# A change to a kernel

A Trainium2 kernel in raw Bass. Each change is traced through the code before it is run; then its result is given, and at the end why.

## The reference

~~~python
import numpy as np
import jax
import jax.numpy as jnp
def _softmax(x, axis=-1):
    return jax.nn.softmax(x, axis=axis)
def _gelu(x):
    return jax.nn.gelu(x, approximate=True)
def _silu(x):
    return jax.nn.silu(x)
def _sigmoid(x):
    return jax.nn.sigmoid(x)
def _layernorm(x, axis=-1, eps=1e-05):
    m = jnp.mean(x, axis=axis, keepdims=True)
    v = jnp.var(x, axis=axis, keepdims=True)
    return (x - m) / jnp.sqrt(v + eps)
def _scatter_add(tgt, idx, src, axis=0):
    return tgt.at[idx].add(src)
def _segment_sum(src, seg, n):
    return jax.ops.segment_sum(src, seg, n)
kernel_name = 'mk_adj_preln_d1_adj_r2_539ac5'
def setup_inputs(seed: int=0):
    np.random.seed(seed)
    _w = jnp.asarray
    def _rec_inputs():
        import jax
        import jax.numpy as jnp
        _gk = jax.random.key(seed)
        x = -0.0002928 + 1 * jax.random.normal(jax.random.fold_in(_gk, 1), (4096, 256), jnp.float32)
        _a = jax.random.bernoulli(jax.random.fold_in(_gk, 2), 0.00390625, (4096, 4096))
        adj = _a.astype(jnp.int32)
        return (x, adj)
    x, adj = _rec_inputs()
    def _L0_gnn_setup():
        import jax, jax.numpy as jnp
        import numpy as np
        N = 4096
        IN_F = 256
        OUT_F = 256
        ALPHA = 0.2
        NEG_INF = -9000000000000000.0
        key = jax.random.key(seed)
        k1, k2, k3, k4, k5 = jax.random.split(key, 5)
        x = jax.random.normal(k1, (N, IN_F), dtype=jnp.float32)
        adj = jax.random.randint(k2, (N, N), 0, 2, dtype=jnp.int32)
        W = jax.random.normal(k3, (OUT_F, IN_F), dtype=jnp.float32) / np.sqrt(IN_F)
        a1 = jax.random.normal(k4, (OUT_F,), dtype=jnp.float32) / np.sqrt(2 * OUT_F)
        a2 = jax.random.normal(k5, (OUT_F,), dtype=jnp.float32) / np.sqrt(2 * OUT_F)
        return {'x': x, 'adj': adj, 'W': W, 'a1': a1, 'a2': a2}
    _L0_gnn_all = _L0_gnn_setup()
    _L0_gnn_in = {k: v for k, v in _L0_gnn_all.items() if k in ('W', 'a1', 'a2')}
    del _L0_gnn_all
    return {'x': x, 'adj': adj, 'L0_gnn_W': _L0_gnn_in['W'], 'L0_gnn_a1': _L0_gnn_in['a1'], 'L0_gnn_a2': _L0_gnn_in['a2']}
def reference(x, adj, L0_gnn_W, L0_gnn_a1, L0_gnn_a2):
    import jax
    import jax.numpy as jnp
    def _L0_gnn_ref(x, adj, W, a1, a2):
        import jax, jax.numpy as jnp
        import numpy as np
        N = 4096
        IN_F = 256
        OUT_F = 256
        ALPHA = 0.2
        NEG_INF = -9000000000000000.0
        h = x @ W.T
        src = h @ a1
        dst = h @ a2
        e = jax.nn.leaky_relu(src[:, None] + dst[None, :], negative_slope=ALPHA)
        e = jnp.where(adj == 0, jnp.float32(NEG_INF), e)
        attention = jax.nn.softmax(e, axis=1)
        h_prime = attention @ h
        return h_prime
    h = jnp.maximum(_layernorm(x, axis=-1), 0.0)
    x = x + _L0_gnn_ref(h, adj, L0_gnn_W, L0_gnn_a1, L0_gnn_a2)
    return x
_drawn_inputs = setup_inputs
def setup_inputs(seed=0):
    import zlib
    import numpy as np
    out = dict(_drawn_inputs(seed))
    spreads = {}
    factors = {'L0_gnn_a1': 4.192}
    for name, (base, spread) in spreads.items():
        noise = np.random.default_rng([zlib.crc32(name.encode()), seed]).standard_normal(out[name].shape)
        drawn = base * np.exp(spread * noise) if base else spread * noise
        out[name] = jnp.asarray(drawn.astype(out[name].dtype))
    for name, factor in factors.items():
        out[name] = (out[name] * factor).astype(out[name].dtype)
    return out
~~~

## The kernel

This version passes the check below. Parts that the changes do not touch are left out, as marked.

~~~python
import concourse.bass as bass
from concourse import mybir
from contextlib import ExitStack
import math
def gat_layer(nc, x, adj, adj_t, w, w_t, a1, a2, out):
    fp32, fp16, u32 = mybir.dt.float32, mybir.dt.float16, mybir.dt.uint32
    ALU, ACT, AX = mybir.AluOpType, mybir.ActivationFunctionType, mybir.AxisListType
    P = 128
    N, F = x.shape
    T = N // P
    KC = F // P
    FW = F + 2
    FD = F + 1
    FP = F + 32
    EPS = 1e-5
    W_PARTS = (slice(0, F), slice(F, FW))
    RB = 8
    NG = T // RB
    WG = RB * P
    HALF = RB // 2
    U = 8
    Q = T // U
    R = 4
    AHEAD = 2
    LATE = 4
    CLOSING = 3
    ROWS_TOGETHER = ((0, 2), (2, 4), (4, 6), (6, 7), (7, 8))
    SOON = T - LATE
    BUSY_START, BUSY_SUMS = 1, 1
    XB = 4
    CT = 512 // P
    CW = CT * P
    PARTS = {0: ((0, 2), (2, 4), (4, 6), (6, 8)), 1: ((0, 4), (4, 8))}
    LOW_PARTS = {0: ((0, 4), (4, 8)), 1: ((0, 4), (4, 8))}
    X_CHUNKS = [(0, 2), (2, 4)] + [(a, a + XB) for a in range(XB, T, XB)]
    BATCHES = [(0, 2), (2, 4), (4, 8), (8, 12), (12, 18), (18, 24), (24, 32)]
    BATCH_OF = {t: m for m, (a, b) in enumerate(BATCHES) for t in range(a, b)}
    BY_VECTOR = [26]
    BY_SCALAR = [0, 1] + list(range(4, 14, 2)) + [15, 19, 21, 23, 24, 25, 29]
    BY_GPSIMD = [2] + list(range(3, 15, 2)) + [14, 16, 17, 18, 20, 22, 27, 28, 30, 31]
    HIGH_BY_VECTOR = []
    HIGH_BY_SCALAR = [2, 6] + list(range(14, T, 2))
    HIGH_BY_GPSIMD = [0, 4, 8, 10, 12]
    SHIFTED = [0, 2, 3, 4, 5, 6]
    KEPT_BY_VECTOR = []
    KEPT_BY_SCALAR = list(range(0, T))
    RN = 8
    RT = 8
    HN_UP = 2.0 ** 11
    W_UP = 2.0 ** 15
    P_UP = 2.0 ** 15
    H_DOWN = 2.0 ** -15
    ONE_UP = 2.0 ** 14
    DEN_LOW = 2.0 ** -6 * P_UP * ONE_UP
    DEN_TINY = 1e-30
    NEG_INF = -9e15
    SLOPE = 0.2
    GC = 4
    D_MARGIN = 1.05 * 2.0 ** 20
    H_UP = HN_UP * W_UP * H_DOWN
    NORM_TINY = 1e-36
    ctx = ExitStack()
    with ctx:
        def sb(name, shape, dt=fp32):
            return ctx.enter_context(nc.sbuf_tensor(name, shape, dt))
        def sem(name):
            return ctx.enter_context(nc.semaphore(name))
        x_sb = sb("x_sb", [P, T, F])
# ... lines 69 to 73 left out
        p_hi = sb("p_hi", [P, R, WG], fp16)
        p_lo = sb("p_lo", [P, R, WG], fp16)
        rows_sb = sb("rows_sb", [P, RB, FD])
# ... lines 77 to 95 left out
        den_scale = sb("den_scale", [P, 1])
# ... lines 97 to 118 left out
        den = sb("den", [P, T])
        inv_den = sb("inv_den", [P, T])
        c_turned = sb("c_turned", [T, P])
        den_least = sb("den_least", [P, 1])
        den_low = sb("den_low", [P, 1])
        den_is_low = sb("den_is_low", [P, 1])
# ... lines 125 to 131 left out
        c_flat = nc.dram_tensor("c_flat", [T, P], fp32, kind="Internal").ap()
        ps = ctx.enter_context(nc.psum_tensor("ps", [P, 8, 512], fp32))
# ... lines 134 to 136 left out
        TB = len(banks_t)
        LAST_IN_BANK_D_TURNED = max(t for t in range(T) if t % TB == TB - 1)
# ... lines 139 to 143 left out
        def in_halves(kept_w):
            return kept_w[:, :, 0:F].rearrange("p c (o n) -> p c o n", o=KC)
# ... lines 146 to 159 left out
        dve_step = sem("dve_step")
# ... lines 161 to 190 left out
        v_hi_gpsimd = sem("v_hi_gpsimd")
        h_kept_vector = sem("h_kept_vector")
        d_most_ready = sem("d_most_ready")
        d_all_spread = sem("d_all_spread")
        d_top_ready = sem("d_top_ready")
        d_early_ready = sem("d_early_ready")
        d_safe_ready = sem("d_safe_ready")
        c_exp_ready = sem("c_exp_ready")
        c_col_ready = sem("c_col_ready")
        s_spread = sem("s_spread")
        gp_ready = sem("gp_ready")
        v_lo_ready = sem("v_lo_ready")
        v_ones_ready = sem("v_ones_ready")
        weights_ready = sem("weights_ready")
        p_hi_ready = sem("p_hi_ready")
        p_lo_ready = sem("p_lo_ready")
        slot_free = sem("slot_free")
        rows_done = sem("rows_done")
        rows_kept = sem("rows_kept")
        den_ready = sem("den_ready")
        inv_den_ready = sem("inv_den_ready")
        out_ready = sem("out_ready")
        last_stored = sem("last_stored")
        rows_free = sem("rows_free")
        c_blocks_ready = sem("c_blocks_ready")
        c_flat_stored = sem("c_flat_stored")
        c_row_loaded = sem("c_row_loaded")
        out_stored = [sem(f"out_stored{k}") for k in range(RB)]
        low_ready = sem("low_ready")
        low_counted = sem("low_counted")
        plain_known = sem("plain_known")
        d_col_ready = sem("d_col_ready")
        d_col_turned = sem("d_col_turned")
        d_row_kept = sem("d_row_kept")
        d_flat_stored = sem("d_flat_stored")
        d_row_loaded = sem("d_row_loaded")
        stores_complete = sem("stores_complete")
# ... lines 228 to 243 left out
        out_v = out.rearrange("(t p) f -> p t f", p=P)
        edges = adj_t.bitcast(u32)
        def turned(part, t):
            ring = hnt_hi if part == "hi" else hnt_lo
            return ring[:, :, t % RT * P:(t % RT + 1) * P]
        def parts_of(table, t, m):
            k0, k1 = table[t][m]
            return slice(k0 * P, k1 * P), m == len(table[t]) - 1, m + 1
        def high_part_of(t):
            for tiles_of, ready in ((HIGH_BY_VECTOR, v_hi_vector), (HIGH_BY_SCALAR, v_hi_scalar),
                                    (HIGH_BY_GPSIMD, v_hi_gpsimd)):
                if t in tiles_of:
                    return ready, tiles_of.index(t) + 1
        def kept(t):
            for tiles_of, ready in ((KEPT_BY_VECTOR, h_kept_vector), (KEPT_BY_SCALAR, h_kept)):
                if t in tiles_of:
                    return ready, tiles_of.index(t) + 1
        def all_kept(engine):
            engine.wait_ge(h_kept, len(KEPT_BY_SCALAR))
            if KEPT_BY_VECTOR:
                engine.wait_ge(h_kept_vector, len(KEPT_BY_VECTOR))
        def in_chunks(bank):
            return ps[:, bank, 0:F].rearrange("p (c n) -> p c n", c=KC)
        block = ctx.enter_context(nc.Block())
        @block.sync
        def _(sp):
            sp.dma_start(w_nat[:], w_v).then_inc(w_nat_loaded, 16)
            for m, (t0, t1) in enumerate(X_CHUNKS):
                sp.dma_start(x_sb[:, t0:t1, :], x_v[:, t0:t1, :]).then_inc(x_loaded[m], 16)
            def load_edges(u, t, g):
                sp.dma_start(adj_sb[:, u % R, :], edges[bass.ds(t * P, P), bass.ds(g * WG, WG)])\
                  .then_inc(adj_loaded[u % R], 16)
            def load_tiles(g, q, first):
                for u in range(U):
                    if u >= R or not first:
                        sp.wait_ge(weights_ready, g * T + q * U + (u - R + 1))
                    load_edges(u, q * U + u, g)
            load_tiles(0, 0, True)
            def load_c(g):
                sp.dma_start(c_row[:, g * WG:(g + 1) * WG],
                             c_flat.rearrange("t p -> (t p)")[g * WG:(g + 1) * WG].partition_broadcast(P))\
                  .then_inc(c_row_loaded, 16)
            load_tiles(0, 1, False)
            sp.wait_ge(c_flat_stored, 16 * (P // T))
            for g in range(1, NG):
                load_c(g)
                if 1 + g < Q:
                    load_tiles(0, 1 + g, False)
            with sp.Fori(1, NG) as g:
                with sp.Fori(0, Q) as q:
                    load_tiles(g, q, False)
            for k in range(RB):
                sp.wait_ge(out_ready, (NG - 1) * RB + k + 1)
                sp.dma_start(out_v[:, (NG - 1) * RB + k, :], rows_sb[:, k, 0:F]).then_inc(last_stored, 16)
            sp.wait_ge(plain_known, 1)
            needed = sp.value_load(plain_needed[0:1, 0:1], min_val=0, max_val=1)
            with sp.If(needed > 0):
                sp.wait_ge(last_stored, 16 * RB)
                sp.sem_inc(stores_complete, 1)
                sp.wait_ge(d_row_kept, 1)
                sp.dma_start(c_flat, c_turned[:]).then_inc(d_flat_stored, 16)
                sp.wait_ge(d_flat_stored, 16)
                sp.dma_start(d_row[:], c_flat.rearrange("t p -> (t p)").partition_broadcast(P)).then_inc(d_row_loaded, 16)
                with sp.Fori(0, T) as b:
                    sp.dma_start(adj_rows, adj.bitcast(u32)[bass.ds(b * P, P), :]).then_inc(adj_rows_loaded, 16)
                    sp.wait_ge(block_out_ready, b + 1)
                    sp.dma_start(out_v[:, bass.ds(b, 1), :], rows_sb[:, 0:1, 0:F]).then_inc(block_stored, 16)
                    sp.wait_ge(block_stored, b * 16 + 16)
                    sp.sem_inc(blocks_finished, 1)
            sp.wait_ge(last_stored, 16 * RB)
        @block.gpsimd
        def _(pool):
            nc.gpsimd.memset(ones[:], 1.0).then_inc(consts_ready, 1)
            nc.gpsimd.memset(eps_sb[:], EPS / HN_UP ** 2).then_inc(consts_ready, 1)
            pool.wait_ge(consts_ready, 2)
            nc.gpsimd.affine_select(out=ident[:], in_=ones[:], compare_op=ALU.is_equal, fill=0.0,
                                    base=0, pattern=[[-1, P]], channel_multiplier=1).then_inc(consts_ready, 1)
            nc.gpsimd.memset(norm_tiny[:], NORM_TINY).then_inc(norm_tiny_ready, 1)
            pool.sem_inc(rows_free, RB)
            nc.gpsimd.memset(v_sb[:, :, 0, F:FD], ONE_UP).then_inc(v_ones_ready, 1)
            def normalise(t):
                pool.wait_ge(rstd_ready, BATCH_OF[t] + 1)
                if t >= RN:
                    pool.wait_ge(hn_turned, t - RN + 1)
                nc.gpsimd.tensor_scalar(hn_sb[:, t % RN, :], x_sb[:, t, :], moments[:, t, 0:1], rstd[:, t:t + 1],
                                        ALU.subtract, ALU.mult).then_inc(hn_gpsimd_ready, 1)
            def value_hi(t):
                pool.wait_ge(*kept(t + 1))
                nc.gpsimd.tensor_copy(v_sb[:, t:t + 2, 0, 0:F], h_sb[:, t:t + 2, 0:F]).then_inc(v_hi_gpsimd, 1)
            pool.wait_ge(norms_ready, 1)
            nc.gpsimd.tensor_scalar(wa_norm[:], norms[:, 0:1], norms[:, 1:2], W_UP ** 2, ALU.mult, ALU.mult)\
                .then_inc(pool_step, 1)
            pool.wait_ge(pool_step, 1)
            for n, factor in enumerate((-0.8, 0.8, -0.8 * H_DOWN)):
                nc.gpsimd.tensor_scalar(exp_scale[:, n:n + 1], wa_norm[:], factor / H_UP, None, ALU.mult)\
                    .then_inc(scales_ready, 1)
            pool.wait_ge(w_scale_ready, 1)
            nc.gpsimd.tensor_scalar(den_scale[:], w_scale[:, 0:1], H_UP / ONE_UP / W_UP, None, ALU.mult)\
                .then_inc(scales_ready, 1)
# ... lines 343 to 347 left out
            normalise(7)
            pool.wait_ge(wa_hi_ready, 1)
            nc.gpsimd.tensor_copy(w2_hi[:], w_hi[:, :, F + 1:FW].to_broadcast([P, KC, P])).then_inc(w2_ready, 1)
            normalise(9)
            normalise(11)
# ... lines 353 to 361 left out
            value_hi(8)
            normalise(27)
            normalise(28)
            normalise(30)
            normalise(31)
            value_hi(10)
            value_hi(12)
            pool.wait_ge(c_blocks_ready, 1)
            for b in range(P // T):
                pool.dma_start(c_flat[:, b * T:(b + 1) * T], c_blocks[b * T:(b + 1) * T, :]).then_inc(c_flat_stored, 16)
            with pool.Fori(0, NG - 1) as g:
                for k in range(RB):
                    pool.wait_ge(out_ready, g * RB + (k + 1))
                    pool.dma_start(out_v[:, bass.ds(g * RB + k, 1), :], rows_sb[:, k:k + 1, 0:F])\
                        .then_inc(out_stored[k], 16)
                for k in range(RB):
                    pool.wait_ge(out_stored[k], g * 16 + 16)
                    pool.sem_inc(rows_free, 1)
        @block.scalar
        def _(act):
            def std_of(m):
                t0, t1 = BATCHES[m]
                act.wait_ge(moments_ready, t1)
                nc.scalar.activation(std[:, t0:t1], moments[:, t0:t1, 1], ACT.Sqrt,
                                     bias=eps_sb[:, 0:1], scale=HN_UP ** -2).then_inc(std_ready, 1)
            def keep_h(t):
                act.wait_ge(h_done, t + 1)
                nc.scalar.activation(h_sb[:, t, :], ps[:, bank_h + t % 2, 0:FW], ACT.Copy, scale=H_DOWN)\
                    .then_inc(h_kept, 1)
            def normalise(t):
                act.wait_ge(shift_ready, SHIFTED.index(BATCH_OF[t]) + 1)
                if t >= RN:
                    act.wait_ge(hn_turned, t - RN + 1)
                nc.scalar.activation(hn_sb[:, t % RN, :], x_sb[:, t, :], ACT.Identity, bias=shift[:, t:t + 1],
                                     scale=rstd[:, t:t + 1]).then_inc(hn_scalar_ready, 1)
            for n, a in enumerate((a1, a2)):
                act.dma_start(a_rows[n * KC:(n + 1) * KC, :], a.rearrange("(c p) -> c p", p=P)).then_inc(a_loaded, 16)
            def split_hn_hi(t):
                act.wait_ge(hn_turned, t + 1)
                if t >= RT:
                    act.wait_ge(h_done, t - RT + 1)
                nc.scalar.activation(turned("hi", t), in_chunks(banks_t[t % TB]), ACT.Relu).then_inc(hnt_hi_ready, 1)
            def value_hi(t):
                act.wait_ge(*kept(t + 1))
                nc.scalar.activation(v_sb[:, t:t + 2, 0, 0:F], h_sb[:, t:t + 2, 0:F], ACT.Copy).then_inc(v_hi_scalar, 1)
            def exp_c(m):
                k0, k1 = PARTS[0][m]
                bank, column = bank_s + k0 // CT, k0 % CT * P
                act.wait_ge(c_bias_ready, 1)
                act.wait_ge(s_spread, k0 // CT + 1)
                nc.scalar.activation(c_row[:, k0 * P:k1 * P], ps[:, bank, column:column + (k1 - k0) * P], ACT.Exp,
                                     bias=exp_bias[:, 0:1], scale=exp_scale[:, 0:1]).then_inc(c_exp_ready, 1)
            def hi_part(t, m):
                part, last, count = parts_of(PARTS, t, m)
                act.wait_ge(gp_ready, 1)
                if last:
                    act.wait_ge(weights_ready, t + 1)
                else:
                    act.wait_ge(part_weights_ready[t], count)
                nc.scalar.activation(p_hi[:, t, part], p_sb[:, t, part], ACT.Copy, scale=p_scale[:, t:t + 1])\
                    .then_inc(p_hi_ready if last else part_hi_ready[t], 1)
            def exp_gp(tiles, n):
                act.wait_ge(gp_args_ready, n)
                nc.scalar.activation(gp[:, :, tiles], gp_args[:, :, tiles], ACT.Exp).then_inc(gp_ready, 1)
            def split_hi(u, t, n):
                act.wait_ge(weights_ready, n + (u + 1))
                act.wait_ge(slot_free, n + (u + 1))
                nc.scalar.activation(p_hi[:, u % R, :], p_sb[:, u % R, :], ACT.Copy, scale=p_scale[:, bass.ds(t, 1)])\
                    .then_inc(p_hi_ready, 1)
# ... lines 431 to 443 left out
            act.wait_ge(w_scale_ready, 1)
            nc.scalar.activation(in_halves(w_hi)[:, 0], w_in_psum[:, 0], ACT.Copy, scale=w_scale[:, 0:1]).then_inc(w_hi_ready, 1)
            act.wait_ge(w_turned, 2)
            act.wait_ge(w_scale_ready, 1)
            nc.scalar.activation(in_halves(w_hi)[:, 1], w_in_psum[:, 1], ACT.Copy, scale=w_scale[:, 0:1]).then_inc(w_hi_ready, 1)
            act.wait_ge(w_turned, KC)
            act.wait_ge(wa_scale_ready, 1)
            nc.scalar.activation(w_hi[:, :, F:FW], wa_in_psum, ACT.Copy, scale=wa_scale[:, 0:1]).then_inc(wa_hi_ready, 1)
            normalise(0)
            std_of(1)
# ... lines 454 to 593 left out
            split_hi(7, 31, 24)
            def keep_rows(g):
                for k in range(RB):
                    act.wait_ge(rows_free, g * RB + (k + 1))
                    act.wait_ge(rows_done, g * RB + (k + 1))
                    nc.scalar.activation(rows_sb[:, k, :], ps[:, k, 0:FD], ACT.Copy).then_inc(rows_kept, 1)
                act.sem_inc(slot_free, 1)
            def tiles_later(g, ahead):
                for u in range(U):
                    if u == ahead:
                        keep_rows(g - 1)
                    split_hi(u, u, g * T)
                with act.Fori(1, Q) as q:
                    for u in range(U):
                        split_hi(u, q * U + u, g * T + q * U)
            tiles_later(1, 1)
            with act.Fori(2, NG) as g:
                tiles_later(g, AHEAD)
            act.wait_ge(plain_known, 1)
            needed = act.value_load(plain_needed[0:1, 0:1], min_val=0, max_val=1)
            with act.If(needed > 0):
                act.wait_ge(d_col_turned, 1)
                nc.scalar.activation(c_turned[:], ps[0:T, 0, 0:P], ACT.Copy).then_inc(d_row_kept, 1)
                with act.Fori(0, T) as b:
                    act.wait_ge(scores_ready, b + 1)
                    nc.scalar.activation(scores, scores, ACT.Exp, bias=row_max[:, 1:2], accum_out=row_sum[:])\
                        .then_inc(exp_ready, 1)
        @block.vector
        def _(dve):
            steps = [0]
            def link(instruction):
                steps[0] += 1
                instruction.then_inc(dve_step, 1)
                dve.wait_ge(dve_step, steps[0])
            def stats_of(t):
                for m, (t0, _) in enumerate(X_CHUNKS):
                    if t == t0:
                        dve.wait_ge(x_loaded[m], 16)
                nc.vector.bn_stats(stats[:, t, :], x_sb[:, t, :]).then_inc(stats_ready, 1)
            def gather(t):
                dve.wait_ge(stats_ready, t + 1)
                nc.vector.bn_aggr(moments[:, t, :], stats[:, t, :]).then_inc(moments_ready, 1)
            def rstd_of(m):
                dve.wait_ge(std_ready, m + 1)
                batch = slice(*BATCHES[m])
                nc.vector.reciprocal(rstd[:, batch], std[:, batch]).then_inc(rstd_ready, 1)
            def shift_of(m):
                batch = slice(*BATCHES[m])
                dve.wait_ge(rstd_ready, m + 1)
                nc.vector.scalar_tensor_tensor(out=shift[:, batch], in0=moments[:, batch, 0], scalar=-1.0,
                                               in1=rstd[:, batch], op0=ALU.mult, op1=ALU.mult).then_inc(shift_ready, 1)
            def split_hn_lo(t):
                dve.wait_ge(hnt_hi_ready, t + 1)
                nc.vector.scalar_tensor_tensor(out=turned("lo", t), in0=in_chunks(banks_t[t % TB]), scalar=0.0,
                                               in1=turned("hi", t), op0=ALU.max, op1=ALU.subtract)\
                    .then_inc(hnt_lo_ready, 1)
            def normalise(t):
                dve.wait_ge(rstd_ready, BATCH_OF[t] + 1)
                if t >= RN:
                    dve.wait_ge(hn_turned, t - RN + 1)
                nc.vector.tensor_scalar(hn_sb[:, t % RN, :], x_sb[:, t, :], moments[:, t, 0:1], rstd[:, t:t + 1],
                                        ALU.subtract, ALU.mult).then_inc(hn_vector_ready, 1)
            def value_lo(t):
                dve.wait_ge(*high_part_of(t))
                nc.vector.tensor_tensor(v_sb[:, t:t + 2, 1, 0:F], h_sb[:, t:t + 2, 0:F], v_sb[:, t:t + 2, 0, 0:F], ALU.subtract)\
                    .then_inc(v_lo_ready, 1)
            def weights_part(t, m):
                part, last, _ = parts_of(PARTS, t, m)
                dve.wait_ge(c_exp_ready, len([e for _, e in PARTS[0] if e <= PARTS[t][m][1]]))
                if m == 0:
                    dve.wait_ge(gp_ready, 1)
                    dve.wait_ge(adj_loaded[t], 16)
                nc.vector.scalar_tensor_tensor(out=p_sb[:, t, part], in0=c_row[:, part], scalar=g_col[:, t:t + 1],
                                               in1=adj_sb[:, t, part], op0=ALU.max, op1=ALU.min)\
                    .then_inc(weights_ready if last else part_weights_ready[t], 1)
            def low_part(t, m):
                part, last, count = parts_of(LOW_PARTS, t, m)
                k1 = LOW_PARTS[t][m][1]
                if last:
                    dve.wait_ge(p_hi_ready, t + 1)
                else:
                    n = [i for i, (_, e) in enumerate(PARTS[t]) if e == k1][0]
                    dve.wait_ge(part_hi_ready[t], n + 1)
                nc.vector.scalar_tensor_tensor(out=p_lo[:, t, part], in0=p_sb[:, t, part], scalar=p_scale[:, t:t + 1],
                                               in1=p_hi[:, t, part], op0=ALU.mult, op1=ALU.subtract)\
                    .then_inc(p_lo_ready if last else part_lo_ready[t], 1)
            def edge_weights(u, t, loads, g):
                dve.wait_ge(adj_loaded[u % R], loads)
                nc.vector.scalar_tensor_tensor(out=p_sb[:, u % R, :], in0=c_row[:, bass.ds(g * WG, WG)],
                                               scalar=g_col[:, bass.ds(t, 1)], in1=adj_sb[:, u % R, :],
                                               op0=ALU.max, op1=ALU.min).then_inc(weights_ready, 1)
            def split_lo(u, t, n):
                dve.wait_ge(p_hi_ready, n + (u + 1))
                nc.vector.scalar_tensor_tensor(out=p_lo[:, u % R, :], in0=p_sb[:, u % R, :], scalar=p_scale[:, bass.ds(t, 1)],
                                               in1=p_hi[:, u % R, :], op0=ALU.mult, op1=ALU.subtract)\
                    .then_inc(p_lo_ready, 1)
# ... lines 690 to 697 left out
            dve.wait_ge(norms_ready, 1)
            nc.vector.reciprocal(w_scale[:], norms[:]).then_inc(w_scale_ready, 1)
            rstd_of(0)
            dve.wait_ge(w_scale_ready, 1)
# ... lines 702 to 822 left out
            dve.wait_ge(h_kept, SOON - 1)
            nc.vector.tensor_reduce(d_most[:], h_sb[:, 0:SOON - 1, F + 1], AX.X, ALU.max).then_inc(d_most_ready, 1)
            split_hn_lo(30)
            split_hn_lo(31)
# ... lines 827 to 830 left out
            dve.wait_ge(d_all_spread, 1)
            nc.vector.tensor_reduce(d_top[:], ps[:, bank_d, 0:LATE * P], AX.X, ALU.max).then_inc(d_top_ready, 1)
            dve.wait_ge(d_turned, 1)
            nc.vector.tensor_reduce(d_early[:], ps[:, banks_t[-1], 0:P], AX.X, ALU.max).then_inc(d_early_ready, 1)
            dve.wait_ge(d_top_ready, 1)
            dve.wait_ge(d_early_ready, 1)
            nc.vector.tensor_scalar(d_safe[:], d_top[:], d_early[:, 0:1], D_MARGIN, ALU.max, ALU.add).then_inc(d_safe_ready, 1)
            dve.wait_ge(scales_ready, 5)
            dve.wait_ge(d_safe_ready, 1)
            nc.vector.tensor_scalar(exp_bias[:], d_safe[:], exp_scale[:, 2:3], None, ALU.mult).then_inc(c_bias_ready, 1)
            dve.wait_ge(c_bias_ready, 1)
            nc.vector.tensor_scalar(gp_args[:, 0, 0:R], h_sb[:, 0:R, F + 1], exp_scale[:, 1:2],
                                    exp_bias[:, 0:1], ALU.mult, ALU.add).then_inc(g_args_ready, 1)
            dve.wait_ge(g_args_ready, 1)
            nc.vector.tensor_scalar(gp_args[:, 1, 0:R], gp_args[:, 0, 0:R], 0.25, math.log(P_UP), ALU.mult, ALU.add)\
# ... lines 846 to 858 left out
            nc.vector.tensor_scalar(gp_args[:, 0, R:T], h_sb[:, R:T, F + 1], exp_scale[:, 1:2],
                                    exp_bias[:, 0:1], ALU.mult, ALU.add).then_inc(g_args_ready, 1)
            edge_weights(2, 2, 16, 0)
            low_part(1, 1)
# ... lines 863 to 965 left out
            def group_den(g):
                dve.wait_ge(rows_kept, g * RB + RB)
                nc.vector.tensor_scalar(den[:, bass.ds(g * RB, RB)], rows_sb[:, :, F], den_scale[:, 0:1],
                                        DEN_TINY, ALU.mult, ALU.max).then_inc(den_ready, 1)
            def group_inverse(g):
                dve.wait_ge(den_ready, g + 1)
                nc.vector.reciprocal(inv_den[:, bass.ds(g * RB, RB)], den[:, bass.ds(g * RB, RB)])\
                    .then_inc(inv_den_ready, 1)
            def rows_out(g, k):
                b = g * RB + k
                dve.wait_ge(inv_den_ready, g + 1)
                nc.vector.scalar_tensor_tensor(out=rows_sb[:, k:k + 1, 0:F], in0=rows_sb[:, k:k + 1, 0:F],
                                               scalar=inv_den[:, bass.ds(b, 1)], in1=x_sb[:, bass.ds(b, 1), :],
                                               op0=ALU.mult, op1=ALU.add).then_inc(out_ready, 1)
            def tiles(g, q, first, rows):
                for u in range(U):
                    if rows and u == 0:
                        group_den(g - 1)
                    edge_weights(u, q * U + u, g * (32 * Q) + q * 32 + 16 * (u // R + 1), g)
                    if rows and u == 0:
                        group_inverse(g - 1)
                    if u > 0 or not first:
                        split_lo(u - 1, q * U + (u - 1), g * T + q * U)
                    if rows:
                        rows_out(g - 1, u)
            dve.wait_ge(c_row_loaded, 16 * (NG - 1))
            with dve.Fori(1, NG) as g:
                tiles(g, 0, True, False)
                tiles(g, 1, False, True)
                with dve.Fori(2, Q) as q:
                    tiles(g, q, False, False)
                split_lo(U - 1, T - 1, g * T + (T - U))
            for k, k1 in ROWS_TOGETHER:
                b, b1 = (NG - 1) * RB + k, (NG - 1) * RB + k1
                dve.wait_ge(rows_done, b1)
                link(nc.vector.tensor_scalar(den[:, b:b1], ps[:, k:k1, F], den_scale[:, 0:1], DEN_TINY,
                                             ALU.mult, ALU.max))
                link(nc.vector.reciprocal(inv_den[:, b:b1], den[:, b:b1]))
                if k == 0:
                    dve.wait_ge(rows_free, (NG - 1) * RB + RB)
                for n in range(k1 - k):
                    nc.vector.scalar_tensor_tensor(out=rows_sb[:, k + n, 0:F], in0=ps[:, k + n, 0:F],
                                                   scalar=inv_den[:, b + n:b + n + 1], in1=x_sb[:, b + n, :],
                                                   op0=ALU.mult, op1=ALU.add).then_inc(out_ready, 1)
            link(nc.vector.tensor_reduce(den_least[:], den[:], AX.X, ALU.min))
            nc.vector.tensor_tensor(den_is_low[:], den_least[:], den_low[:], ALU.is_lt).then_inc(low_ready, 1)
            dve.wait_ge(low_counted, 1)
            nc.vector.tensor_scalar(plain_needed[:], ps[0:1, 0, 0:1], 1.0, None, ALU.min).then_inc(plain_known, 1)
            dve.wait_ge(plain_known, 1)
            needed = dve.value_load(plain_needed[0:1, 0:1], min_val=0, max_val=1)
            with dve.If(needed > 0):
                link(nc.vector.tensor_scalar(unit[:], wa_norm[:], 1.0 / H_UP, None, ALU.mult))
                nc.vector.tensor_scalar(d_col[:], h_sb[:, :, F + 1], unit[:, 0:1], None, ALU.mult).then_inc(d_col_ready, 1)
                link(nc.vector.tensor_scalar(s_col[:], h_sb[:, :, F], unit[:, 0:1], None, ALU.mult))
                dve.wait_ge(stores_complete, 1)
                dve.wait_ge(d_row_loaded, 16)
                SCORE_STEPS = 8
                with dve.Fori(0, T) as b:
                    def ordered(step, instruction):
                        instruction.then_inc(score_step, 1)
                        dve.wait_ge(score_step, b * SCORE_STEPS + (step + 1))
                    ordered(0, nc.vector.tensor_scalar(scores, d_row[:], s_col[:, bass.ds(b, 1)], None, ALU.add))
                    ordered(1, nc.vector.scalar_tensor_tensor(out=scores, in0=scores, scalar=SLOPE, in1=scores,
                                                              op0=ALU.mult, op1=ALU.max))
                    dve.wait_ge(adj_rows_loaded, b * 16 + 16)
                    ordered(2, nc.vector.scalar_tensor_tensor(out=scores, in0=adj_rows, scalar=0.0, in1=scores,
                                                              op0=ALU.not_equal, op1=ALU.mult))
                    ordered(3, nc.vector.tensor_scalar(masks, adj_rows, 0.0, NEG_INF, ALU.is_equal, ALU.mult))
                    ordered(4, nc.vector.tensor_tensor(scores, scores, masks, ALU.add))
                    ordered(5, nc.vector.tensor_reduce(row_max[:, 0:1], scores, AX.X, ALU.max))
                    nc.vector.tensor_scalar(row_max[:, 1:2], row_max[:, 0:1], -1.0, None, ALU.mult)\
# ... lines 1037 to 1052 left out
        def _(pe):
            pe.sem_inc(slot_free, R)
            def keep_busy(bank, count):
                for _ in range(count):
                    nc.tensor.matmul(ps[:, bank, 0:P], ones[:], ones[:], start=True, stop=True)
# ... lines 1058 to 1066 left out
            def turn_w(c, o):
                out = ps[:, bank_w + c, o * P:(o + 1) * P + 2]
                beside = ident_a[:, 0:P + 2] if o else ident_a[:, 2:P + 4]
                return nc.tensor.matmul(out, w_nat[:, o, c * P:(c + 1) * P], beside, start=False, stop=(o == KC - 1))
# ... lines 1071 to 1073 left out
            pe.wait_ge(sumsq_ready, 2)
            nc.tensor.matmul(ps[:, bank_n, 0:2], ones[:], sumsq[:], start=True, stop=True).then_inc(sumsq_summed, 1)
            turn_w(0, 1).then_inc(w_turned, 1)
            turn_w(1, 0)
            turn_w(1, 1).then_inc(w_turned, 1)
            def turn(t):
                for tiles_of, ready in ((BY_VECTOR, hn_vector_ready), (BY_SCALAR, hn_scalar_ready),
                                        (BY_GPSIMD, hn_gpsimd_ready)):
                    if t in tiles_of:
                        pe.wait_ge(ready, tiles_of.index(t) + 1)
                if t >= TB:
                    pe.wait_ge(hnt_lo_ready, t - TB + 1)
                for c in range(KC):
                    last = nc.tensor.transpose(ps[:, banks_t[t % TB], c * P:(c + 1) * P],
                                               hn_sb[:, t % RN, c * P:(c + 1) * P], ident[:])
                last.then_inc(hn_turned, 1)
            def bank_of(t):
                return ps[:, bank_h + t % 2, 0:FW]
            def project_hi(t):
                pe.wait_ge(hnt_hi_ready, t + 1)
                if t >= 2:
                    pe.wait_ge(*kept(t - 2))
                if t == 0:
                    pe.wait_ge(w_hi_ready, KC)
                    pe.wait_ge(wa_hi_ready, 1)
                for c in range(KC):
                    nc.tensor.matmul(bank_of(t), turned("hi", t)[:, c, :], w_hi[:, c, 0:FW], start=(c == 0), stop=False)
            def project_w_lo(t):
                if t == 0:
                    pe.wait_ge(w_lo_ready, KC + 1)
                for c in range(KC):
                    nc.tensor.matmul(bank_of(t), turned("hi", t)[:, c, :], w_lo[:, c, 0:FW], start=False, stop=False)
            def project_lo(t):
                pe.wait_ge(hnt_lo_ready, t + 1)
                for c in range(KC):
                    last = nc.tensor.matmul(bank_of(t), turned("lo", t)[:, c, :], w_hi[:, c, 0:FW],
                                            start=False, stop=(c == KC - 1))
                last.then_inc(h_done, 1)
            def turn_s(t):
                pe.wait_ge(*kept(t))
                last = nc.tensor.transpose(ps[:, bank_s + t // CT, t % CT * P:(t % CT + 1) * P],
                                           h_sb[:, t, F:F + 1].to_broadcast([P, P]), ident[:])
                if t % CT == CT - 1:
                    last.then_inc(s_spread, 1)
            def spread_d():
                pe.wait_ge(w2_ready, 1)
                pe.wait_ge(hnt_hi_ready, T)
                a = SOON % RT * P
                for c in range(KC):
                    last = nc.tensor.matmul(ps[:, bank_d, 0:LATE * P], w2_hi[:, c, :], hnt_hi[:, c, a:a + LATE * P],
                                            start=(c == 0), stop=(c == KC - 1))
                last.then_inc(d_all_spread, 1)
            def turn_d():
                pe.wait_ge(d_part_ready, 1)
                pe.wait_ge(hnt_lo_ready, LAST_IN_BANK_D_TURNED + 1)
                nc.tensor.transpose(ps[:, banks_t[-1], 0:P], d_up[:, 0:1].to_broadcast([P, P]), ident[:]).then_inc(d_turned, 1)
# ... lines 1130 to 1267 left out
            turn_s(7)
            def product(u, t, k, part, v, start, stop):
                width = F if v else FD
                return nc.tensor.matmul(ps[:, k, 0:width], part[:, u % R, k * P:(k + 1) * P],
                                        v_sb[:, bass.ds(t, 1), v, 0:width],
                                        start=start, stop=stop, skip_group_check=True)
            def sums(u, t, n, g, first):
                pe.wait_ge(p_hi_ready, n + (u + 1))
                for k in range(RB):
                    if first:
                        pe.wait_ge(rows_kept, (g - 1) * RB + (k + 1))
                    product(u, t, k, p_hi, 0, first, False)
                    product(u, t, k, p_hi, 1, False, False)
                pe.wait_ge(p_lo_ready, n + (u + 1))
                for k in range(RB):
                    done = product(u, t, k, p_lo, 0, False, False)
                done.then_inc(slot_free, 1)
            def sums_in_parts(t):
                for m, (k0, k1) in enumerate(PARTS[t]):
# ... lines 1287 to 1291 left out
                    for k in range(k0, k1):
                        if t == 0 and k == bank_h:
                            pe.wait_ge(*kept(T - 2))
                        if t == 0 and k == bank_h + 1:
                            pe.wait_ge(*kept(T - 1))
                        product(t, t, k, p_hi, 0, t == 0, False)
                        product(t, t, k, p_hi, 1, False, False)
                for m, (k0, k1) in enumerate(LOW_PARTS[t]):
                    _, last, count = parts_of(LOW_PARTS, t, m)
                    if last:
                        pe.wait_ge(p_lo_ready, t + 1)
                    else:
                        pe.wait_ge(part_lo_ready[t], count)
                    for k in range(k0, k1):
                        done = product(t, t, k, p_lo, 0, False, False)
                done.then_inc(slot_free, 1)
            def last_sums(t, n, closing):
                for k in range(RB):
                    for u in range(U - closing, U):
                        if k == 0:
                            pe.wait_ge(p_lo_ready, n + (u + 1))
                        product(u, t + u, k, p_hi, 0, False, False)
                        product(u, t + u, k, p_hi, 1, False, False)
                        done = product(u, t + u, k, p_lo, 0, False, u == U - 1)
                        if u < U - 1 and k == RB - 1:
                            done.then_inc(slot_free, 1)
                    done.then_inc(rows_done, 1)
            def tiles(g, q, first, last, closing=2):
                n = g * T + q * U
                for u in range(U - closing if last else U):
                    sums(u, q * U + u, n, g, first and u == 0)
                if last:
                    last_sums(q * U, n, closing)
            def group(g, closing):
                tiles(g, 0, True, False)
                with pe.Fori(1, Q - 1) as q:
                    tiles(g, q, False, False)
                tiles(g, Q - 1, False, True, closing)
            pe.wait_ge(v_ones_ready, 1)
            def first_group(q, closing):
                for u in range(U - closing):
                    pe.wait_ge(v_lo_ready, q * (U // 2) + (u // 2 + 1))
                    sums(u, q * U + u, q * U, 0, False)
            for t in range(U):
                pe.wait_ge(v_lo_ready, t // 2 + 1)
                if t in PARTS:
                    sums_in_parts(t)
                else:
                    sums(t, t, 0, 0, False)
            with pe.Fori(1, Q - 1) as q:
                first_group(q, 0)
            first_group(Q - 1, 1)
            pe.wait_ge(v_lo_ready, T // 2)
            last_sums(T - U, T - U, 1)
            with pe.Fori(1, NG - 1) as g:
                group(g, 2)
            group(NG - 1, CLOSING)
            pe.wait_ge(low_ready, 1)
            nc.tensor.matmul(ps[0:1, 0, 0:1], den_is_low[:], ones[:, 0:1], start=True, stop=True).then_inc(low_counted, 1)
            pe.wait_ge(plain_known, 1)
            needed = pe.value_load(plain_needed[0:1, 0:1], min_val=0, max_val=1)
            with pe.If(needed > 0):
                pe.wait_ge(d_col_ready, 1)
                nc.tensor.transpose(ps[0:T, 0, 0:P], d_col[:], ident[:]).then_inc(d_col_turned, 1)
                with pe.Fori(0, T) as b:
                    def turn_weights(n):
                        for c in range(GC):
                            j = (n * GC + c) * P
                            last = nc.tensor.transpose(ps[:, 1 + n % 2, c * P:(c + 1) * P], scores[:, j:j + P], ident[:])
                        last.then_inc(weights_turned, 1)
                    pe.wait_ge(exp_ready, b + 1)
                    turn_weights(0)
                    for n in range(T // GC):
                        if n + 1 < T // GC:
                            turn_weights(n + 1)
                        pe.wait_ge(weights_kept, b * (T // GC) + (n + 1))
                        for c in range(GC):
                            half = 2 + 2 * (n % 2) + c // 2
                            last = nc.tensor.matmul(ps[:, 0, 0:F], rows_sb[:, half, (c % 2) * P:(c % 2 + 1) * P],
                                                    h_sb[:, n * GC + c, 0:F], start=(n + c == 0),
                                                    stop=(n * GC + c == T - 1))
                    last.then_inc(block_done, 1)
def kernel(x, adj, L0_gnn_W, L0_gnn_a1, L0_gnn_a2):
    import numpy as np
# ... lines 1376 to 1388 left out
    args = [nc.dram_tensor(name, a.shape, mybir.dt.from_np(a.dtype), kind="ExternalInput").ap()
            for name, a in arrays.items()]
    out = nc.dram_tensor("out", arrays["x"].shape, mybir.dt.float32, kind="ExternalOutput").ap()
# ... lines 1392 to 1394 left out
~~~

## The check

Each version is built for the chip and then run in the instruction-level simulator with its race detector on. The run must end, and the outputs must be finite and agree with the reference within bounds. A version can fail by a data race, a semaphore race, a deadlock, NaN or inf, wrong values, a read of memory that it has not written, or a refusal by the build. The simulator fills memory that was never written with NaN and refuses most reads of bytes that still belong to an earlier tile. The race detector takes semaphore waits and drains, with what follows from them, as order. Queue order serves between TensorE's matmuls and transposes, except in the row-tile case below; on another engine it does not order a compute instruction's write after an earlier compute instruction's read, whatever the distance. It also counts as data races, when nothing orders them, two engines on one PSUM bank and 32-partition quadrant, reads included; two matmuls from different row tiles of one tiling mode into one bank and quadrant; and two Pool instructions in which different Q7 cores both read or both write the same 16 partitions, the cores being counted from each operand's start partition. A wait on an engine's compute instruction covers its earlier compute instructions. Most reads of SBUF or PSUM bytes last written under another tensor's name are refused, padding included.

## Change 1, to the kernel above

~~~diff
--- before.py
+++ after.py
@@ -24,7 +24,8 @@
     AHEAD = 2
     LATE = 4
     CLOSING = 3
-    ROWS_TOGETHER = ((0, 2), (2, 4), (4, 6), (6, 7), (7, 8))
+    FIRST_OF_LAST = (NG - 1) * RB
+    LATE_ROW = 5
     SOON = T - LATE
     BUSY_START, BUSY_SUMS = 1, 1
     XB = 4
@@ -206,6 +207,12 @@
         p_lo_ready = sem("p_lo_ready")
         slot_free = sem("slot_free")
         rows_done = sem("rows_done")
+        den_summed = sem("den_summed")
+        den_taken = sem("den_taken")
+        last_inverse_ready = sem("last_inverse_ready")
+        den_least_ready = sem("den_least_ready")
+        late_row_scaled = sem("late_row_scaled")
+        late_row_ready = sem("late_row_ready")
         rows_kept = sem("rows_kept")
         den_ready = sem("den_ready")
         inv_den_ready = sem("inv_den_ready")
@@ -292,9 +299,20 @@
             with sp.Fori(1, NG) as g:
                 with sp.Fori(0, Q) as q:
                     load_tiles(g, q, False)
-            for k in range(RB):
-                sp.wait_ge(out_ready, (NG - 1) * RB + k + 1)
-                sp.dma_start(out_v[:, (NG - 1) * RB + k, :], rows_sb[:, k, 0:F]).then_inc(last_stored, 16)
+            def store_last(k):
+                if k == LATE_ROW:
+                    sp.wait_ge(late_row_ready, 1)
+                else:
+                    sp.wait_ge(out_ready, FIRST_OF_LAST + (k + 1 if k < LATE_ROW else k))
+                sp.dma_start(out_v[:, FIRST_OF_LAST + k, :], rows_sb[:, k, 0:F]).then_inc(last_stored, 16)
+            store_last(0)
+            store_last(1)
+            store_last(2)
+            store_last(3)
+            store_last(4)
+            store_last(6)
+            store_last(LATE_ROW)
+            store_last(7)
             sp.wait_ge(plain_known, 1)
             needed = sp.value_load(plain_needed[0:1, 0:1], min_val=0, max_val=1)
             with sp.If(needed > 0):
@@ -377,6 +395,13 @@
                 for k in range(RB):
                     pool.wait_ge(out_stored[k], g * 16 + 16)
                     pool.sem_inc(rows_free, 1)
+            pool.wait_ge(den_least_ready, 1)
+            pool.wait_ge(den_taken, RB)
+            nc.gpsimd.tensor_scalar(den_is_low[:], den[:, T - 1:T], den_least[:, 0:1], den_low[:, 0:1], ALU.min, ALU.is_lt)\
+                .then_inc(low_ready, 1)
+            pool.wait_ge(late_row_scaled, 1)
+            nc.gpsimd.tensor_tensor(rows_sb[:, LATE_ROW, 0:F], rows_sb[:, LATE_ROW, 0:F], x_sb[:, FIRST_OF_LAST + LATE_ROW, :],
+                                    ALU.add).then_inc(late_row_ready, 1)
         @block.scalar
         def _(act):
             def std_of(m):
@@ -609,6 +634,12 @@
             tiles_later(1, 1)
             with act.Fori(2, NG) as g:
                 tiles_later(g, AHEAD)
+            act.wait_ge(rows_free, FIRST_OF_LAST + RB)
+            act.wait_ge(last_inverse_ready, LATE_ROW + 1)
+            act.wait_ge(rows_done, FIRST_OF_LAST + LATE_ROW + 1)
+            late = FIRST_OF_LAST + LATE_ROW
+            nc.scalar.activation(rows_sb[:, LATE_ROW, 0:F], ps[:, LATE_ROW, 0:F], ACT.Copy, scale=inv_den[:, late:late + 1])\
+                .then_inc(late_row_scaled, 1)
             act.wait_ge(plain_known, 1)
             needed = act.value_load(plain_needed[0:1, 0:1], min_val=0, max_val=1)
             with act.If(needed > 0):
@@ -995,20 +1026,34 @@
                 with dve.Fori(2, Q) as q:
                     tiles(g, q, False, False)
                 split_lo(U - 1, T - 1, g * T + (T - U))
-            for k, k1 in ROWS_TOGETHER:
-                b, b1 = (NG - 1) * RB + k, (NG - 1) * RB + k1
-                dve.wait_ge(rows_done, b1)
-                link(nc.vector.tensor_scalar(den[:, b:b1], ps[:, k:k1, F], den_scale[:, 0:1], DEN_TINY,
-                                             ALU.mult, ALU.max))
-                link(nc.vector.reciprocal(inv_den[:, b:b1], den[:, b:b1]))
-                if k == 0:
-                    dve.wait_ge(rows_free, (NG - 1) * RB + RB)
-                for n in range(k1 - k):
-                    nc.vector.scalar_tensor_tensor(out=rows_sb[:, k + n, 0:F], in0=ps[:, k + n, 0:F],
-                                                   scalar=inv_den[:, b + n:b + n + 1], in1=x_sb[:, b + n, :],
-                                                   op0=ALU.mult, op1=ALU.add).then_inc(out_ready, 1)
-            link(nc.vector.tensor_reduce(den_least[:], den[:], AX.X, ALU.min))
-            nc.vector.tensor_tensor(den_is_low[:], den_least[:], den_low[:], ALU.is_lt).then_inc(low_ready, 1)
+            def last_inverse(k, k1):
+                b, b1 = FIRST_OF_LAST + k, FIRST_OF_LAST + k1
+                dve.wait_ge(den_summed, k1)
+                nc.vector.tensor_scalar(den[:, b:b1], ps[:, k:k1, F], den_scale[:, 0:1], DEN_TINY,
+                                        ALU.mult, ALU.max).then_inc(den_taken, k1 - k)
+                dve.wait_ge(den_taken, k1)
+                nc.vector.reciprocal(inv_den[:, b:b1], den[:, b:b1]).then_inc(last_inverse_ready, k1 - k)
+            def last_row(k):
+                b = FIRST_OF_LAST + k
+                dve.wait_ge(last_inverse_ready, k + 1)
+                dve.wait_ge(rows_done, FIRST_OF_LAST + k + 1)
+                nc.vector.scalar_tensor_tensor(out=rows_sb[:, k, 0:F], in0=ps[:, k, 0:F],
+                                               scalar=inv_den[:, b:b + 1], in1=x_sb[:, b, :],
+                                               op0=ALU.mult, op1=ALU.add).then_inc(out_ready, 1)
+            dve.wait_ge(rows_free, FIRST_OF_LAST + RB)
+            last_inverse(0, 2)
+            last_inverse(2, 4)
+            last_row(0)
+            last_row(1)
+            last_inverse(4, 6)
+            last_row(2)
+            last_row(3)
+            last_inverse(6, 7)
+            last_row(4)
+            nc.vector.tensor_reduce(den_least[:], den[:, 0:T - 1], AX.X, ALU.min).then_inc(den_least_ready, 1)
+            last_inverse(7, 8)
+            last_row(6)
+            last_row(7)
             dve.wait_ge(low_counted, 1)
             nc.vector.tensor_scalar(plain_needed[:], ps[0:1, 0, 0:1], 1.0, None, ALU.min).then_inc(plain_known, 1)
             dve.wait_ge(plain_known, 1)
@@ -1316,16 +1361,43 @@
                         if u < U - 1 and k == RB - 1:
                             done.then_inc(slot_free, 1)
                     done.then_inc(rows_done, 1)
-            def tiles(g, q, first, last, closing=2):
+            def closing_sums(t, n, closing):
+                def high_values(k):
+                    for u in range(U - closing, U):
+                        if k == 0:
+                            pe.wait_ge(p_lo_ready, n + (u + 1))
+                        product(u, t + u, k, p_hi, 0, False, False)
+                        done = product(u, t + u, k, p_lo, 0, False, False)
+                    done.then_inc(den_summed, 1)
+                def low_values(k):
+                    pe.wait_ge(den_taken, k + 1)
+                    for u in range(U - closing, U):
+                        done = product(u, t + u, k, p_hi, 1, False, u == U - 1)
+                    done.then_inc(rows_done, 1)
+                high_values(0)
+                high_values(1)
+                high_values(2)
+                high_values(3)
+                low_values(0)
+                low_values(1)
+                high_values(4)
+                high_values(5)
+                low_values(2)
+                low_values(3)
+                high_values(6)
+                low_values(4)
+                high_values(7)
+                low_values(5)
+                low_values(6)
+                low_values(7)
+            def tiles(g, q, first, last, closing):
                 n = g * T + q * U
                 for u in range(U - closing if last else U):
                     sums(u, q * U + u, n, g, first and u == 0)
-                if last:
-                    last_sums(q * U, n, closing)
             def group(g, closing):
-                tiles(g, 0, True, False)
+                tiles(g, 0, True, False, closing)
                 with pe.Fori(1, Q - 1) as q:
-                    tiles(g, q, False, False)
+                    tiles(g, q, False, False, closing)
                 tiles(g, Q - 1, False, True, closing)
             pe.wait_ge(v_ones_ready, 1)
             def first_group(q, closing):
@@ -1345,7 +1417,9 @@
             last_sums(T - U, T - U, 1)
             with pe.Fori(1, NG - 1) as g:
                 group(g, 2)
+                last_sums(T - U, g * T + (T - U), 2)
             group(NG - 1, CLOSING)
+            closing_sums(T - U, (NG - 1) * T + (T - U), CLOSING)
             pe.wait_ge(low_ready, 1)
             nc.tensor.matmul(ps[0:1, 0, 0:1], den_is_low[:], ones[:, 0:1], start=True, stop=True).then_inc(low_counted, 1)
             pe.wait_ge(plain_known, 1)
~~~

### Trace

1. The hunks in order.
 - Constants: `ROWS_TOGETHER` goes. `FIRST_OF_LAST` = (4-1)*8 = 24 and `LATE_ROW` = 5 come in (T=32, RB=8, NG=4, U=8, Q=4, R=4).
 - Six new semaphores.
 - Sync: the last stores go in the order 0,1,2,3,4,6,5,7. Row 5 waits on `late_row_ready`.
 - Pool: writes `den_is_low`, then adds `x_sb` into `rows_sb[:, 5]`.
 - Scalar: scales PSUM bank 5 into `rows_sb[:, 5]`.
 - Vector: `last_inverse` and `last_row` replace the loop, and row 5 is omitted.
 - Tensor: `closing_sums` replaces `last_sums` in group 3. `last_sums` moves out of `tiles` for groups 1 and 2.

2. Store counts. `out_ready` is 24 after three groups of `rows_out`. The vector queue then does rows 0,1,2,3,4,6,7, giving 25 to 31. Sync waits for 25..29 on rows 0..4, 24+6=30 for row 6 and 31 for row 7. Row 6 is the sixth increment, so the counts match. `last_stored` reaches 8*16=128 and is only waited on at that total.

3. Moved `last_sums`. The old call used `q*U` with q=3, which is 24, and n = g*32+24. The new call has `T - U` = 24 and `g * T + (T - U)`. These are equal, and `tiles` with `last` still stops at u=5 for closing 2.

4. Does the loss of `slot_free` increments in `closing_sums` starve the scalar engine? The last `split_hi` waits for 96+24+8=128. `slot_free` starts at 4. Groups 0 to 2 supply 32 each: in group 1, 30 from `sums`, 1 from `last_sums` and 1 from `keep_rows`. That makes 100. Group 3 must supply 28; its `sums` cover 24+5=29 tiles. The closing tiles 29, 30, 31 sit in slots 1, 2, 3, which no later tile overwrites. No starvation.

5. Arithmetic of the split sum. `high_values(k)` adds hi and lo weights times `v=0` with width FD for u=5,6,7. `low_values` adds hi weights times `v=1` with width F=256, so it does not touch column 256. Column F is complete at `den_summed`. All three products per tile appear once, and none has start=True, so no bits are cleared. The accumulation group is read half-way; the Trainium skill's PSUM page says hardware allows a synchronised read of a partial sum in the middle of a group. Only the read's ordering then matters. The products carry `skip_group_check=True`.

6. PE against Vector, run by hand.
 - PE: H0 H1 H2 H3 make `den_summed` 1..4. Vector `last_inverse(0,2)` waits for 2 and reads banks 0,1 while PE is on 2,3. Its increment takes `den_taken` to 2.
 - L0 waits for 1, L1 for 2: both after that read. `last_inverse(2,4)` reads banks 2,3 while PE can be on 0,1,4,5; L2 waits for 3, met only at 4.
 - `last_row(0)` waits for `rows_done` 25, raised by L0. PE does not return to bank 0 until the count matmul.
 - `last_inverse(4,6)` waits for 6 and reads banks 4,5. PE may do L2, L3, H6, then L4 waits for 5, met at 6.
 - `last_inverse(6,7)` waits for 7, raised by H6, and reads bank 6; PE may be on 4, 7 and 5. L6 waits for 7.
 - `last_row(4)` waits for 29, raised by L4. `last_inverse(7,8)` waits for H7, which needs only L4 before it. L7 waits for 8.
 - `last_row(6)` and `last_row(7)` wait for 31 and 32, raised by L6 and L7.
 Every wait is met by something earlier in the other queue. No cycle and no shared bank.

7. Increments of 2 on Vector instructions (`den_taken`, `last_inverse_ready`). The overview says compute semaphores increment by 1, whereas the code until now gives compute instructions 1 and uses larger values on `sem_inc`. Whether an engine instruction's update may carry 2 is not settled by the Trainium skill beyond that line. The two-argument `then_inc(sem, 16)` shows that the call takes a value, but a refusal cannot be excluded. As to counting, one writer in one queue raises each, so no wait can be met by a different increment. This stays a residual risk.

8. Same-engine order on Vector. `reciprocal` reads `den` after `den_taken` of k1. `last_row` reads `inv_den` after `last_inverse_ready`. The reduce reads `den[:, 0:31]`: columns 24..30 are covered by the wait for 7, columns 0..23 by the `den_ready` waits of `group_inverse`. The rows are written after `rows_free` 32 = 8+24. Removing `link` calls keeps `steps` and `dve_step` in step.

9. Scalar on bank 5. It waits for `last_inverse_ready` 6, raised when columns 28,29 are inverted and so after Vector read bank 5, and for `rows_done` 30, raised by L5. Vector never reads bank 5 again, and PE goes on to banks 6,7. Column 29 of `inv_den` is ready. `rows_free` 32 covers group 2's row 5 store and, through `out_ready`, its `rows_out`. Copy with a [P,1] scale has the form of `split_hi`. PSUM to SBUF is legal for this engine.

10. Pool operands. `den`, `den_least`, `den_low`, `rows_sb` and `x_sb` are all SBUF, so the no-PSUM rule holds. Two fp32 pointer scalars match the form in `normalise`. `den[:, 31]` is ready at `den_taken` 8, and `den_least` at its own semaphore. `min(den31, least of the rest) < den_low` equals the old test.

11. Who writes `den_low`? The writing line is left out. Vector read it in the old version, and Vector waits for `scales_ready` 5 although only four such increments are printed, so the fifth may be this one. A Vector writer would be covered by the Pool's wait for `den_least_ready`. A Pool writer counted in `scales_ready` is covered through Vector's wait. This closes for those two cases only.

12. The late row on Pool. The in-place add waits for `late_row_scaled`. Each Q7 core handles the same partitions in both operands, and the preceding Pool instruction writes `den_is_low`, unrelated bytes. `x_sb` row 29 arrived before `rstd_ready`, on which Pool waited. Sync stores after `late_row_ready`.

13. The count matmul writes bank 0 after `low_ready`, now raised by Pool. Is Vector's read of bank 0 in `last_row(0)` still ordered? Pool waited for `den_least_ready`, whose instruction stands after rows 0 to 4 in the Vector queue, and that wait covers them. Rows 6 and 7 use other banks. Vector reads bank 0 again after `low_counted`.

14. The fallback branch. Its `rows_sb` use follows `stores_complete`, which needs `last_stored` 128 and therefore the late row. The early `d_col` transpose uses bank 0 only, already free.

15. Weighing. No race, cycle or changed value is found. The riskiest new access is Vector's read of column F between the two halves of a bank's accumulation; `pe.wait_ge(den_taken, k + 1)` closes it. What remains is the increment of 2 and the unseen `den_low` writer. The forecast is a pass.

Verdict before the run: it passes the check (chance of passing: 87 in 100).

### Result

The version passed the check. It also gave the right result on a Trainium2 chip.

## Why change 1 passed

A near version failed with a data race:

~~~text
PsumBankConflict: PSUM bank conflict (core 0): DVE READ(ps) and the earlier PE WRITE(ps) both use PSUM bank 0, partitions 0-31, and nothing orders them: the earlier instruction is PE instruction #3295 and engine DVE is only synchronized with PE instructions through #3292.
Prior Instruction I-4996 :  PE Matmult out=[dt.float32@ps_set:[[4096, 128], [1, 256]]] in=[dt.float16@v_sb_set+18144:[[18432, 128], [1, 256]], dt.float16@p_hi_set+3072:[[4096, 128], [1, 128]]] start_tensor_calc=False stop_tensor_calc=True tile_size=(128, 128) tile_position=(0, 0)  update:S[rows_done]++1
[cut]
~~~

From that version to this one (the hunks that bear on the fault; 4 others are left out):

~~~diff
--- before.py
+++ after.py
@@ -208,4 +209,9 @@
         rows_done = sem("rows_done")
         den_summed = sem("den_summed")
+        den_taken = sem("den_taken")
+        last_inverse_ready = sem("last_inverse_ready")
+        den_least_ready = sem("den_least_ready")
+        late_row_scaled = sem("late_row_scaled")
+        late_row_ready = sem("late_row_ready")
         rows_kept = sem("rows_kept")
         den_ready = sem("den_ready")
@@ -998,28 +1028,31 @@
                 split_lo(U - 1, T - 1, g * T + (T - U))
             def last_inverse(k, k1):
-                b, b1 = (NG - 1) * RB + k, (NG - 1) * RB + k1
+                b, b1 = FIRST_OF_LAST + k, FIRST_OF_LAST + k1
                 dve.wait_ge(den_summed, k1)
-                link(nc.vector.tensor_scalar(den[:, b:b1], ps[:, k:k1, F], den_scale[:, 0:1], DEN_TINY,
-                                             ALU.mult, ALU.max))
-                link(nc.vector.reciprocal(inv_den[:, b:b1], den[:, b:b1]))
-            def last_rows(k, k1):
-                for n in range(k, k1):
-                    b = (NG - 1) * RB + n
-                    dve.wait_ge(rows_done, n + 1 + ROWS_BEFORE)
-                    nc.vector.scalar_tensor_tensor(out=rows_sb[:, n, 0:F], in0=ps[:, n, 0:F],
-                                                   scalar=inv_den[:, b:b + 1], in1=x_sb[:, b, :],
-                                                   op0=ALU.mult, op1=ALU.add).then_inc(out_ready, 1)
-            dve.wait_ge(rows_free, (NG - 1) * RB + RB)
+                nc.vector.tensor_scalar(den[:, b:b1], ps[:, k:k1, F], den_scale[:, 0:1], DEN_TINY,
+                                        ALU.mult, ALU.max).then_inc(den_taken, k1 - k)
+                dve.wait_ge(den_taken, k1)
+                nc.vector.reciprocal(inv_den[:, b:b1], den[:, b:b1]).then_inc(last_inverse_ready, k1 - k)
+            def last_row(k):
+                b = FIRST_OF_LAST + k
+                dve.wait_ge(last_inverse_ready, k + 1)
+                dve.wait_ge(rows_done, FIRST_OF_LAST + k + 1)
+                nc.vector.scalar_tensor_tensor(out=rows_sb[:, k, 0:F], in0=ps[:, k, 0:F],
+                                               scalar=inv_den[:, b:b + 1], in1=x_sb[:, b, :],
+                                               op0=ALU.mult, op1=ALU.add).then_inc(out_ready, 1)
+            dve.wait_ge(rows_free, FIRST_OF_LAST + RB)
             last_inverse(0, 2)
-            last_rows(0, 2)
             last_inverse(2, 4)
-            last_rows(2, 4)
+            last_row(0)
+            last_row(1)
             last_inverse(4, 6)
-            last_rows(4, 5)
-            last_inverse(6, 8)
-            last_rows(5, 6)
-            link(nc.vector.tensor_reduce(den_least[:], den[:], AX.X, ALU.min))
-            nc.vector.tensor_tensor(den_is_low[:], den_least[:], den_low[:], ALU.is_lt).then_inc(low_ready, 1)
-            last_rows(6, 8)
+            last_row(2)
+            last_row(3)
+            last_inverse(6, 7)
+            last_row(4)
+            nc.vector.tensor_reduce(den_least[:], den[:, 0:T - 1], AX.X, ALU.min).then_inc(den_least_ready, 1)
+            last_inverse(7, 8)
+            last_row(6)
+            last_row(7)
             dve.wait_ge(low_counted, 1)
             nc.vector.tensor_scalar(plain_needed[:], ps[0:1, 0, 0:1], 1.0, None, ALU.min).then_inc(plain_known, 1)
@@ -1338,12 +1371,24 @@
                     done.then_inc(den_summed, 1)
                 def low_values(k):
+                    pe.wait_ge(den_taken, k + 1)
                     for u in range(U - closing, U):
                         done = product(u, t + u, k, p_hi, 1, False, u == U - 1)
                     done.then_inc(rows_done, 1)
                 high_values(0)
-                for k in range(1, RB):
-                    high_values(k)
-                    low_values(k - 1)
-                low_values(RB - 1)
+                high_values(1)
+                high_values(2)
+                high_values(3)
+                low_values(0)
+                low_values(1)
+                high_values(4)
+                high_values(5)
+                low_values(2)
+                low_values(3)
+                high_values(6)
+                low_values(4)
+                high_values(7)
+                low_values(5)
+                low_values(6)
+                low_values(7)
             def tiles(g, q, first, last, closing):
                 n = g * T + q * U
~~~

The most exposed access is Vector's read of column `F`. In `last_inverse(0, 2)` it reads `ps[:, k:k1, F]` after `dve.wait_ge(den_summed, k1)`, while each bank still has its `low_values` matmuls to come. The same banks are then written by `product(u, t + u, k, p_hi, 1, False, u == U - 1)`.

`pe.wait_ge(den_taken, k + 1)` keeps them apart. `den_taken` is raised by the read itself, to 2, 4, 6, 7 and 8, so L0 and L1 start after the read of banks 0 and 1, and so on for each bank.

The near version lacked that wait. After `high_values(1)` it ran `low_values(0)`, three matmuls. The message fits: Vector was synchronized only through #3292, and #3295 is a width-256 matmul with stop set that updates `rows_done`, the last of `low_values(0)`. The Vector reader is likely the `tensor_scalar` of `last_inverse(0, 2)`, since `last_rows` waited on `rows_done`.

The rule that two engines may not share a bank and quadrant unordered comes from the check and from the Trainium skill's PSUM page, which describes a real hardware error. Running `high_values(2)` and `high_values(3)` first only gives PE work meanwhile; the wait gives the order.

Bank 5, read by Scalar, is held by `last_inverse_ready` at 6 and `rows_done` at 30.

The trace in hindsight. The forecast was right. Step 6 decided it: it walks every `den_taken` and `den_summed` value against the banks, and step 15 names the wait that the near version lacked. Step 7 left open whether a compute instruction may raise a semaphore by 2; the build, the simulator and the chip run accepted `then_inc(den_taken, k1 - k)`. Step 11 rested on left-out lines for the writer of `den_low`; the pass shows that the new Pool read raised no complaint, though that writer stays unprinted. The fallback branch in step 14 was argued from the code; whether any run entered it is not shown.

To carry over. When a change reads part of a PSUM bank between two halves of its accumulation, check for waits in both directions: the reader on the first half, and the later matmuls into that bank on the read itself.
